# A change to a kernel

A Trainium2 kernel in raw Bass. Each change is traced through the code before it is run; then its result is given, and at the end why.

## The kernel

This version passes the check below. Parts that the changes do not touch are left out, as marked.

~~~python
from contextlib import ExitStack
import concourse.bass as bass
from concourse import mybir
F32 = mybir.dt.float32
BF16 = mybir.dt.bfloat16
F16 = mybir.dt.float16
I32 = mybir.dt.int32
ALU = mybir.AluOpType
ACT = mybir.ActivationFunctionType
AX_X = mybir.AxisListType.X
# ... lines 11 to 16 stand in the diff
SG = 4
DW = 3
CHUNK_W = 16
HBATCH = 4
HTILE = 4
# ... lines 22 to 28 left out
SETW = 33
def ceil_div(a, b):
    return (a + b - 1) // b
def gnn_program(nc, x, src, dst, typ, rel, msg_w, msg_b, upd_w, upd_b, gate_w, gate_b,
                W1l, b1l, W1r, W2l, b2l, W2r, out):
    N, D = x.shape
    E = src.shape[0]
    NREL = rel.shape[0]
    C = D // 4
    DH = D // P
    assert D == 256
    NB = ceil_div(N, P)
# ... lines 41 to 43 left out
    EFULL = E // P
    EREM = E - EFULL * P
    NG = ceil_div(NCH, GC)
    EB = ceil_div(NG * GC, P)
    RK = next(k for k in range(ceil_div(NREL, P), NREL + 1) if NREL % k == 0)
    RP = NREL // RK
# ... lines 50 to 55 left out
    SGC = SG * GC
    SGW = 8 * ceil_div(int(SGC * P * N / E) + 24, 8)
# ... lines 58 to 64 stand in the diff
    SLOPE = GC * P * N / E
    SLACK = ceil_div(3 * int(E ** 0.5) * N, E)
# ... lines 67 to 73 stand in the diff
    table_rel = nc.dram_tensor("table_relations", (NREL, RW), F32, kind="Internal").ap()
    counts = nc.dram_tensor("edge_counts", (WD * DW, P, NB, SGW), BF16, kind="Internal").ap()
    tables = [nc.dram_tensor(f"table_h{k}", (N, D), F32, kind="Internal").ap() for k in (1, 2, 3)]
    with ExitStack() as ctx:
        def sem(name):
            return ctx.enter_context(nc.semaphore(name))
        def sb(name, shape, dt=F32, scope=None):
            return (scope or ctx).enter_context(nc.sbuf_tensor(name, shape, dt))
        bank = [ctx.enter_context(nc.psum_tensor(f"bank{i}", [P, 512], F32)) for i in range(8)]
# ... lines 83 to 85 left out
        agg = arena[:, 0:DH * AGGW].rearrange("p (h n) -> p h n", h=DH)
# ... lines 87 to 89 left out
        row_w = {"block_rows": max(NB * TW, sum(pass0_w.values())), "rel_parts": RK * 3 * RW // 2, "seg_row": AGGW}
# ... lines 91 to 93 left out
        def lent_rows(name, rows=P, widths=pass0_w):
            at = sum(w for n, w in list(widths.items())[:list(widths).index(name)])
            return rows_arena[0:rows, at:at + widths[name]]
        type_idx = sb("type_idx", [P, EB * P], I32)
        src_idx = sb("src_idx", [P, EB * P], I32)
        dst_f = sb("dst_f", [P, EB * P])
        dst_local = sb("dst_local", [P, NG * GC])
        base0 = sb("base0", [P, NG])
        base_cur = sb("base_cur", [P, NG])
        base_int = sb("base_int", [1, NG], I32)
        base_step = sb("base_step", [P, 1])
# ... lines 105 to 111 stand in the diff
        ddst = sb("ddst", [P, NB])
        s_sum = sb("s_sum", [P, NB])
# ... lines 114 to 124 left out
        seg_row = lent_rows("seg_row", SETW, row_w)
        pick = sb("pick", [SETW, 2], F32, pass0)
        setup = ExitStack()
        def lent(name, rows=P):
            at = sum(w for n, w in list(arena_w.items())[:list(arena_w).index(name)])
# ... lines 130 to 231 left out
        with nc.Block() as block:
# ... lines 233 to 252 left out
            def _(act):
# ... lines 254 to 273 left out
                for i, n in enumerate(w_order):
                    act.wait_ge(s_wT, i + 1)
                    ps = turned_bank[:, :]
# ... lines 277 to 289 left out
            def _(pool):
                done = [0]
                def step(ins):
                    done[0] += 1
                    ins.then_inc(s_pool, 1)
                    pool.wait_ge(s_pool, done[0])
                pool.memset(x_rows[:, NB - 1, :], 0.0).then_inc(s_x_pad, 1)
                step(pool.memset(ident[:], 0.0))
                step(pool.affine_select(out=ident[:], in_=ident[:], compare_op=ALU.not_equal, fill=1.0,
                                        base=0, pattern=[[-1, P]], channel_multiplier=1))
                pool.memset(ones[:], 1.0).then_inc(s_const, 1)
                pool.iota(iota_b[:], pattern=[[1, P]], base=0, channel_multiplier=0,
# ... lines 302 to 308 stand in the diff
                pool.iota(least[:, 0, :], pattern=[[1, NG]], base=0, channel_multiplier=0,
                          allow_small_or_imprecise_dtypes=True).then_inc(s_const, 1)
                pool.wait_ge(s_w, 16 * n_w_dmas)
                for a, n in enumerate(("msg", "upd")):
# ... lines 313 to 319 left out
                    pool.sem_inc(s_K, 1)
# ... lines 321 to 351 left out
            def _(dve):
                done = [0]
                def step(ins):
                    done[0] += 1
                    ins.then_inc(s_v, 1)
                    dve.wait_ge(s_v, done[0])
# ... lines 358 to 375 left out
                def window_base():
# ... lines 377 to 380 left out
                    dve.sem_inc(s_first_cp, 1)
                    step(dve.tensor_scalar(least[:, 1, :], least[:, 0, :], SLOPE, -float(SLACK), ALU.mult, ALU.add))
                    step(dve.tensor_scalar(least[:, 2, :], least[:, 1, :], 2.0 * SLACK, None, ALU.add))
                    step(dve.tensor_tensor(least[:, 0, :], base0[0:1, :], least[:, 1, :], ALU.is_lt))
                    step(dve.tensor_tensor(least[:, 1, :], base0[0:1, :], least[:, 2, :], ALU.is_gt))
# ... lines 386 to 400 stand in the diff
                    step(dve.scalar_tensor_tensor(out=src_dst_key[:], in0=idx_f[:, 1, C0:C0 + NDP], scalar=float(CHUNK_W),
                                                  in1=from_first, op0=ALU.mult, op1=ALU.add))
# ... lines 403 to 520 left out
        def pass0_tiles():
            return (lent_rows("types_i", RP).bitcast(I32).rearrange("p (r e) -> p r e", r=TYPES),
                    lent_rows("types_h", RP).bitcast(F16).rearrange("p (r e) -> p r e", r=2),
                    lent_rows("type_hot", RP).bitcast(BF16).rearrange("p (r k e) -> p r k e", r=2, k=RK),
                    lent_rows("msg").rearrange("p (r c f) -> p r c f", r=2, c=GC))
        def edge_pass(k):
# ... lines 527 to 530 left out
            with ExitStack() as tmp, ExitStack() as rctx:
                def lsem(name):
                    return rctx.enter_context(nc.semaphore(f"{name}_{k}"))
# ... lines 534 to 538 left out
                s_hot_d = lsem("s_hotd")
                s_seg = lsem("s_seg")
                s_add = lsem("s_add")
                s_free = lsem("s_free")
# ... lines 543 to 568 left out
                with nc.Fori(0, rounds) as _round:
                    with nc.Block() as block:
# ... lines 571 to 615 left out
                        def _(dve):
                            dve.tensor_tensor(dst_local[:, :].rearrange("p (g c) -> p g c", c=GC),
                                              dst_f[:, 0:NG * GC].rearrange("p (g c) -> p g c", c=GC),
                                              base_cur[:, :].unsqueeze(2).to_broadcast([P, NG, GC]),
                                              ALU.subtract).then_inc(s_base, 1)
                            dve.tensor_copy(base_int[:, :], base_cur[0:1, :]).then_inc(s_base, 1)
                            if first:
                                dve.memset(types_i, 0).then_inc(s_init, 1)
                                dve.memset(msg, 0.0).then_inc(s_base, 1)
                                dve.wait_ge(s_base, 3)
                                dve.memset(msg[:, :, :, D + SETW - 1], 1.0).then_inc(s_base, 1)
                            dve.wait_ge(s_base, 4 if first else 2)
                            def type_hots(g):
                                dve.wait_ge(s_types_h, g + 1)
# ... lines 630 to 635 left out
                            def window_hots(g):
# ... lines 637 to 643 stand in the diff
                            def messages(g):
                                dve.wait_ge(s_rows[g % ring], rows_full(g))
                                if g >= 2:
                                    dve.wait_ge(s_seg, g - 1)
# ... lines 648 to 652 left out
                                dve.wait_ge(s_msg, GC * g + chunks_of(g))
                                dve.sem_inc(s_free, 1)
                            def add_window(g):
                                dve.wait_ge(s_seg, g + 1)
                                if g >= 1:
                                    dve.wait_ge(s_add, g)
                                at = dve.value_load(base_int[0:1, g:g + 1], min_val=0, max_val=N - 1)
                                ps = seg_bank[g % 2][:, 0:DH * WINDOW].rearrange("p (h w) -> p h w", h=DH)
                                if first:
                                    dst_row = seg_row[:, bass.ds(at, WINDOW)]
                                    dve.tensor_tensor(dst_row, dst_row,
                                                      seg_bank[g % 2][0:SETW, DH * WINDOW:(DH + 1) * WINDOW], ALU.add)
                                dst_cols = agg[:, :, bass.ds(at, WINDOW)]
                                dve.tensor_tensor(dst_cols, dst_cols, ps, ALU.add).then_inc(s_add, 1)
# ... lines 667 to 763 left out
        def node_stage(k):
# ... lines 765 to 768 left out
            with ExitStack() as tmp:
                def lsem(name):
                    stage_sems.append(tmp.enter_context(nc.semaphore(f"{name}_n{k}")))
                    return stage_sems[-1]
# ... lines 773 to 847 left out
                        def step(ins):
                            track(ins)
                            dve.wait_ge(s_c, done[0])
# ... lines 851 to 871 left out
                                step(dve.scalar_tensor_tensor(out=vec[:, b % 2, :], in0=bias["msg"][:, :],
                                                              scalar=s_sum[:, b:b + 1], in1=ps,
                                                              op0=ALU.mult, op1=ALU.add))
# ... lines 875 to 983 left out
        def one_round_layer(k):
            first, final = k == 0, k == 3
            norm = first or final
            ring = RING0 if first else RING
# ... lines 988 to 992 left out
            groups = NG if first else G0
# ... lines 994 to 1012 stand in the diff
                return P if order[j] < NFULL else NREM
            def counts_at(slot):
# ... lines 1015 to 1018 left out
            assert all(a + 2 < t for a, t in zip(split_slot, split_step))
# ... lines 1020 to 1025 stand in the diff
            with ExitStack() as tmp:
                layer_sems = []
# ... lines 1028 to 1048 stand in the diff
                    s_types = [lsem(f"s_types{i}") for i in range(TYPES)]
                    s_types_h, s_type_hot, s_rel_mm, s_msg = (lsem(n) for n in ("s_typesh", "s_typehot", "s_relmm", "s_msg"))
# ... lines 1051 to 1054 left out
                    s_count_out = [lsem(f"s_count_out{i}") for i in range(COUNT_BUFS)]
                    s_rdeg, s_ddst, s_vT, s_vT_cp, s_o = (
# ... lines 1057 to 1062 stand in the diff
                    hT = sb(f"fhT{k}", [P, 2, D], F32, tmp)
                    parts = (lent_rows("parts", P, split_w).bitcast(BF16)
# ... lines 1065 to 1068 left out
                    s_batch = [lsem(f"s_batch{i}") for i in range(2)]
                    s_tile = [lsem(f"s_tile{i}") for i in range(ATILES)]
# ... lines 1071 to 1078 stand in the diff
                    return work[:, j % WORK, :]
                def tile_of(u):
# ... lines 1081 to 1084 left out
                with nc.Block() as block:
                    @block.gpsimd
# ... lines 1087 to 1093 stand in the diff
                                    out=rows[:, g % ring, c, :], out_offset=None, in_=table[:, :],
                                    in_offset=bass.IndirectOffsetOnAxis(ap=src_idx[:, col:col + 1], axis=0),
                                ).then_inc(s_rows[g % ring], 16)
                            for i, c in enumerate(pool_rel(g)):
# ... lines 1098 to 1101 left out
                                ).then_inc(s_rows[g % ring], 16)
                    @block.sync
                    def _(sp):
# ... lines 1105 to 1114 stand in the diff
                            n, b = rows_of(j), order[j]
                            sp.dma_start(h_in[0:n, j % HB, :], table[b * P:b * P + n, :]).then_inc(s_h[j % HB], 16)
# ... lines 1117 to 1186 left out
                    @block.scalar
                    def _(act):
# ... lines 1189 to 1195 stand in the diff
                                        act.copy(types_h[:, g % 2, :], types_i[:, g % TYPES, :]).then_inc(s_types_h, 1)
                            if not first:
                                for i, (b, n) in enumerate(batches_h):
                                    half = h_batch[:, i % 2, 0:n, :]
                                    if s == split_slot[i]:
                                        act.wait_ge(s_batch[i % 2], 16 * sum(batch_dmas(q) for q in range(i % 2, i + 1, 2)))
                                        act.copy(parts[:, b:b + n, 0, :], half).then_inc(s_part1, 1)
                                    if s == split_slot[i] + 1:
                                        act.wait_ge(s_rest, i + 1)
                                        act.copy(parts[:, b:b + n, 1, :], half).then_inc(s_part2, 1)
                                for j in at(s, -1):
# ... lines 1207 to 1209 left out
                                    act.copy(hT[:, j % 2, :], bank[6][:, 0:D]).then_inc(s_hT_cp, 1)
                            if first:
# ... lines 1212 to 1214 left out
                                for b in at(s, 3):
# ... lines 1216 to 1218 left out
                                    act.copy(vT[:, b % 2, :], bank[7][:, 0:D]).then_inc(s_vT_cp, 1)
# ... lines 1220 to 1223 left out
                            else:
# ... lines 1225 to 1230 stand in the diff
                        def track(ins):
                            done[0] += 1
                            ins.then_inc(s_c, 1)
                        def step(ins):
                            track(ins)
                            dve.wait_ge(s_c, done[0])
# ... lines 1237 to 1267 stand in the diff
                            if g >= 2:
                                dve.wait_ge(s_seg, g - 1)
                            for c in range(chunks_of(g)):
# ... lines 1271 to 1276 left out
                                dve.tensor_tensor(msg[:, g % 2, c, 0:D + 1], relation,
# ... lines 1278 to 1295 stand in the diff
                            dve.tensor_scalar(lo_hot[:, i % 2, :], iota_b[:, :], src_lo[:, i:i + 1], None, ALU.is_equal)
                            dve.tensor_scalar(key_hot[:, i % 2, :], iota_key[:, :], src_dst_key[:, i:i + 1], None,
                                              ALU.is_equal).then_inc(s_count_hot, 1)
                        def count_add(i):
# ... lines 1300 to 1306 left out
                            at_col = dve.value_load(chunk_at[0:1, i:i + 1], min_val=0, max_val=SGW - CHUNK_W)
# ... lines 1308 to 1315 left out
                        def split_rest(i):
# ... lines 1317 to 1319 left out
                            dve.tensor_tensor(half, half, parts[:, b:b + n, 0, :], ALU.subtract).then_inc(s_rest, 1)
                        def split_last(i):
# ... lines 1322 to 1324 left out
                            dve.tensor_tensor(parts[:, b:b + n, 2, :], h_batch[:, i % 2, 0:n, :],
# ... lines 1326 to 1332 stand in the diff
                                for h in range(DH):
                                    cols = agg[:, h, bass.ds(at_col, SGW)]
# ... lines 1335 to 1337 left out
                            dve.sem_inc(s_dense_added, 1)
# ... lines 1339 to 1343 left out
                        def clear(b):
# ... lines 1345 to 1351 stand in the diff
                                if b >= 2:
                                    dve.wait_ge(s_vT, b - 1)
                                step(dve.scalar_tensor_tensor(out=vec[:, b % 2, :], in0=bias["msg"][:, :],
                                                              scalar=s_sum[:, b:b + 1], in1=ps,
                                                              op0=ALU.mult, op1=ALU.add))
                                dve.scalar_tensor_tensor(out=vec[:, b % 2, :], in0=vec[:, b % 2, :],
                                                         scalar=ddst[:, b:b + 1], in1=node_tile(b),
                                                         op0=ALU.mult, op1=ALU.add).then_inc(s_take, 1)
# ... lines 1360 to 1377 left out
                        def give(b):
# ... lines 1379 to 1381 left out
                            dve.sem_inc(s_y, 1)
# ... lines 1383 to 1388 left out
                        def normalise(b):
                            dve.wait_ge(s_std, b + 1)
                            dve.tensor_scalar(node_tile(b), node_tile(b), mv[:, b, 0:1], rstd[:, 1, b:b + 1],
                                              ALU.subtract, ALU.mult).then_inc(s_ready, 1)
                        if first:
                            for g in range(min(2, NG)):
                                type_hots(g)
                            for i in counts_at(0):
# ... lines 1397 to 1405 stand in the diff
                                if s + 2 < NG:
# ... lines 1407 to 1409 left out
                                for i in counts_at(s):
# ... lines 1411 to 1418 stand in the diff
                                for i in range(len(batches_h)):
                                    if split_slot[i] + 1 == s:
# ... lines 1421 to 1428 stand in the diff
                                for b in at(s, 2):
# ... lines 1430 to 1445 left out
                    def _(pe):
                        def relations(g):
                            pe.wait_ge(s_type_hot, g + 1)
                            for c in range(chunks_of(g)):
# ... lines 1450 to 1452 left out
                                if r >= 2:
                                    before, chunk = made[r - 2]
# ... lines 1455 to 1486 stand in the diff
                                pe.wait_ge(s_counted, i)
                            for h, (lo, hi) in enumerate(halves):
# ... lines 1489 to 1516 left out
                        def z_product(j):
                            pe.wait_ge(s_hT_cp, j + 1)
                            if j >= 1:
                                pe.wait_ge(s_take, j)
                            for h in range(DH):
                                last = pe.matmul(bank[7][:, 0:D], hT[:, j % 2, h * P:(h + 1) * P], wT[Wr][:, h, :],
                                                 start=(h == 0), stop=(h == DH - 1))
# ... lines 1524 to 1544 stand in the diff
                            pe.wait_ge(s_take, b + 1)
# ... lines 1546 to 1559 left out
                        for s in range(slots):
                            if first:
                                if s < NG:
# ... lines 1563 to 1568 stand in the diff
                                    product(b)
                                for b in at(s, 3):
                                    turn(b)
# ... lines 1572 to 1581 stand in the diff
                                    if unit_slot[u] == s:
# ... lines 1583 to 1599 left out
def kernel(**inputs):
# ... lines 1601 to 1606 left out
    for name in _INS:
        a = _np.ascontiguousarray(inputs[name])
        arrays[f"in_{name}_dram"] = a
        args.append(nc.dram_tensor(f"in_{name}_dram", a.shape, _mybir.dt.from_np(a.dtype), kind="ExternalInput").ap())
# ... lines 1611 to 1614 left out
~~~

## The check

Each version is built for the chip and then run in the instruction-level simulator with its race detector on. The run must end, and the outputs must be finite and agree with the reference within bounds. A version can fail by a data race, a semaphore race, a deadlock, NaN or inf, wrong values, a read of memory that it has not written, or a refusal by the build. The simulator fills memory that was never written with NaN and refuses most reads of bytes that still belong to an earlier tile. The race detector takes semaphore waits and drains, with what follows from them, as order. Queue order serves between TensorE's matmuls and transposes, except in the row-tile case below; on another engine it does not order a compute instruction's write after an earlier compute instruction's read, whatever the distance. It also counts as data races, when nothing orders them, two engines on one PSUM bank and 32-partition quadrant, reads included; two matmuls from different row tiles of one tiling mode into one bank and quadrant; and two Pool instructions in which different Q7 cores both read or both write the same 16 partitions, the cores being counted from each operand's start partition. A wait on an engine's compute instruction covers its earlier compute instructions. Most reads of SBUF or PSUM bytes last written under another tensor's name are refused, padding included.

## Change 1, to the kernel above

~~~diff
--- before.py
+++ after.py
@@ -11,6 +11,8 @@
 P = 128
 WINDOW = 48
 GC = 4
+GW = 3
+WIDE = 128
 TYPES = 3
 POOL_REL = ((0, 1),)
 RING0, RING = 4, 4
@@ -58,7 +60,7 @@
     HH = ceil_div(NB, 2)
     TPW = ceil_div(NB, HTILE)
     assert G0 > 0 and DW * SGW <= 512 and HH * CHUNK_W <= 512 and NG + NDP <= 508
-    AGGW = NB * P + max(WINDOW, SGW)
+    AGGW = NB * P + max(WINDOW, WIDE, SGW)
     TW = D + 4
     RW = D + 2
     assert N < PAD_DST and EB <= 8 and NB <= 128
@@ -67,7 +69,7 @@
     def first_dst_at_least(g):
         return int(SLOPE * g - SLACK) - 1
     def dst_below(g):
-        return int(SLOPE * g + SLACK) + 2 + WINDOW
+        return int(SLOPE * g + SLACK) + 2 + WIDE
     def chunks_of(g):
         return min(GC, NCH - GC * g)
     table0 = nc.dram_tensor("table_scaled_x", (N, TW), F32, kind="Internal").ap()
@@ -105,7 +107,7 @@
         rounds_int = sb("rounds_int", [1, 1], I32)
         ident = sb("ident", [P, P])
         ones = sb("ones", [P, P])
-        iota_w = sb("iota_w", [P, WINDOW])
+        iota_w = sb("iota_w", [P, WIDE])
         wT = {n: sb(f"wT_{n}", [P, DH, D]) for n in ("msg", "upd", "W1l", "W1r", "W2l", "W2r")}
         bias = {n: sb(f"bias_{n}", [P, D]) for n in ("msg", "upd", "b1l", "b2l")}
         rdeg = sb("rdeg", [P, NB])
@@ -302,7 +304,7 @@
                           allow_small_or_imprecise_dtypes=True).then_inc(s_const, 1)
                 pool.iota(iota_key_f, pattern=[[1, NB * CHUNK_W]], base=0, channel_multiplier=0,
                           allow_small_or_imprecise_dtypes=True).then_inc(s_const, 1)
-                pool.iota(iota_w[:], pattern=[[1, WINDOW]], base=0, channel_multiplier=0,
+                pool.iota(iota_w[:], pattern=[[1, WIDE]], base=0, channel_multiplier=0,
                           allow_small_or_imprecise_dtypes=True).then_inc(s_const, 1)
                 pool.iota(type_id[:], pattern=[[RP, RK]], base=0, channel_multiplier=1,
                           allow_small_or_imprecise_dtypes=True).then_inc(s_const, 1)
@@ -386,15 +388,20 @@
                     step(dve.tensor_tensor(least[:, 0, :], least[:, 0, :], least[:, 1, :], ALU.add))
                     step(dve.tensor_reduce(small[0:1, 3:4], least[:, 0, :], AX_X, ALU.add))
                     local = dst_local[:, :]
-                    step(dve.tensor_tensor(local.rearrange("p (g c) -> p g c", c=GC),
-                                           dst_f[:, 0:NG * GC].rearrange("p (g c) -> p g c", c=GC),
-                                           base0[:, :].unsqueeze(2).to_broadcast([P, NG, GC]), ALU.subtract))
+                    for g0, n in ((0, NG // GW * GW), (NG // GW * GW, NG % GW)):
+                        if n:
+                            per = min(n, GW)
+                            span = slice(g0 * GC, (g0 + n) * GC)
+                            step(dve.tensor_tensor(local[:, span].rearrange("p (w c) -> p w c", c=per * GC),
+                                                   dst_f[:, span].rearrange("p (w c) -> p w c", c=per * GC),
+                                                   base0[:, g0:g0 + n:per].unsqueeze(2)
+                                                   .to_broadcast([P, n // per, per * GC]), ALU.subtract))
                     real = [(P, 0, EFULL)] + ([(EREM, EFULL, EFULL + 1)] if EREM else [])
                     for rows, c0, c1 in real:
                         if c1 > c0:
                             dve.tensor_scalar(outside[0:rows, 0, c0:c1], local[0:rows, c0:c1], 0.0, None, ALU.is_lt)
                             step(dve.tensor_scalar(outside[0:rows, 1, c0:c1], local[0:rows, c0:c1],
-                                                   float(WINDOW - 1), None, ALU.is_gt))
+                                                   float(WIDE - 1), None, ALU.is_gt))
                     step(dve.tensor_reduce(small[:, 0:1], outside[:, :, :].rearrange("p a c -> p (a c)"), AX_X, ALU.add))
                     from_first = outside[:, 0, 0:NDP]
                     step(dve.tensor_tensor(from_first, dst_f[:, C0:C0 + NDP], chunk_first[:], ALU.subtract))
@@ -637,7 +644,7 @@
                                 if g >= 2:
                                     dve.wait_ge(s_seg, g - 1)
                                 dve.tensor_tensor(hot[:, g % 2, :, :],
-                                                  iota_w[:, :].unsqueeze(1).to_broadcast([P, GC, WINDOW]),
+                                                  iota_w[:, 0:WINDOW].unsqueeze(1).to_broadcast([P, GC, WINDOW]),
                                                   dst_local[:, g * GC:(g + 1) * GC].unsqueeze(2)
                                                   .to_broadcast([P, GC, WINDOW]),
                                                   ALU.is_equal).then_inc(s_hot_d, 1)
@@ -994,19 +1001,25 @@
             units = 0 if first else WD * NB
             unit_slot = [3 + u * (groups - 3 - EARLY) // units for u in range(units)]
             added_slot = [unit_slot[NB * (w + 1) - 1] for w in range(0 if first else WD)]
-            last_group, last_dense = [], []
+            windows = ceil_div(groups, GW)
+            def last_quad(w):
+                return min(groups, GW * (w + 1)) - 1
+            TURN = 2 if first else 1
+            def turned_at(slot):
+                return [w for w in range(windows) if last_quad(w) + TURN == slot]
+            last_window, last_dense = [], []
             for b in range(NB):
-                last_group.append(max([g for g in range(groups) if first_dst_at_least(g) < P * (b + 1)
-                                       and (first or dst_below(g) > P * b)], default=-1))
+                last_window.append(max([w for w in range(windows) if first_dst_at_least(GW * w) < P * (b + 1)
+                                        and (first or dst_below(GW * w) > P * b)], default=-1))
                 last_dense.append(max([w for w in range(len(added_slot)) if
                                        first_dst_at_least(G0 + SG * DW * w) < P * (b + 1)], default=-1))
-            ready = [max(last_group[b] + 2, added_slot[last_dense[b]] + 1 if last_dense[b] >= 0 else 0) for b in range(NB)]
+            ready = [max(last_quad(last_window[b]) + TURN + 1 if last_window[b] >= 0 else 0, added_slot[last_dense[b]] + 1 if last_dense[b] >= 0 else 0) for b in range(NB)]
             order = sorted(range(NB), key=lambda b: (ready[b], b))
             start = []
             for j, b in enumerate(order):
                 start.append(max([ready[b]] + ([start[j - 1] + 1 + first] if j else []) +
                                  ([start[j - WORK] + 10] if j >= WORK and norm else [])))
-            slots = max(start[-1] + 8, groups + 2)
+            slots = max(start[-1] + 8, groups + TURN)
             def at(slot, after):
                 return [j for j in range(NB) if start[j] + after == slot]
             def rows_of(j):
@@ -1020,6 +1033,8 @@
             batches_h = [(b, min(HBATCH, NB - b)) for b in range(0, NB, HBATCH)]
             def pool_rel(g):
                 return [c for c in POOL_REL[g % len(POOL_REL)] if c < chunks_of(g)] if first else []
+            def made_edges(g):
+                return min(E, (GC * g + len(pool_rel(g))) * P), min(E, (GC * g + chunks_of(g)) * P)
             made = [(g, c) for g in range(NG) for c in range(chunks_of(g)) if c not in pool_rel(g)] if first else []
             def products(g):
                 return sum(chunks_of(i) - len(pool_rel(i)) for i in range(g))
@@ -1028,21 +1043,33 @@
                 def lsem(name):
                     layer_sems.append(tmp.enter_context(nc.semaphore(f"{name}_f{k}")))
                     return layer_sems[-1]
-                hot = sb(f"fhot{k}", [P, 2, GC, WINDOW], F32, tmp)
                 stats = sb(f"fstats{k}", [P, 2, 6], F32, tmp)
                 mv = sb(f"fmv{k}", [P, NB, 2], F32, tmp)
                 rstd = sb(f"frstd{k}", [P, 2, NB], F32, tmp)
                 work = sb(f"work{k}", [P, WORK, D], F32, tmp)
                 s_rows = [lsem(f"s_rows{i}") for i in range(ring)]
-                s_start, s_hot_d, s_seg, s_add, s_free = (lsem(n) for n in ("s_start", "s_hotd", "s_seg", "s_add", "s_free"))
+                s_start, s_hot_d, s_seg, s_add, s_free, s_evac, s_turned = (
+                    lsem(n) for n in ("s_start", "s_hotd", "s_seg", "s_add", "s_free", "s_evac", "s_turned"))
+                window_sum = dst_f[:, 0:2 * (D + 2)].rearrange("p (r f) -> p r f", r=2)
                 s_c, s_a, s_take, s_y, s_var, s_std, s_ready = (
                     lsem(n) for n in ("s_c", "s_a", "s_take", "s_y", "s_var", "s_std", "s_ready"))
                 s_work = [lsem(f"s_work{i}") for i in range(WORK)] if norm else []
                 s_store = [lsem(f"s_store{i}") for i in range(WORK)]
                 if first:
-                    rows = lent_rows("rows").rearrange("p (r c f) -> p r c f", r=ring, c=GC)
-                    rel_rows = lent_rows("rel_rows").rearrange("p (r c f) -> p r c f", r=ring, c=max(map(len, POOL_REL)))
-                    types_i, types_h, type_hot, msg = pass0_tiles()
+                    made_w = max(GC - len(i) for i in POOL_REL) * P
+                    fast_w = {"rows": ring * GC * TW, "rel_rows": ring * max(map(len, POOL_REL)) * RW,
+                              "msg": 2 * GC * (D + 2), "hot": 2 * GC * WIDE, "types_i": TYPES * made_w,
+                              "types_h": made_w, "type_hot": RK * made_w}
+                    assert sum(fast_w.values()) <= row_w["block_rows"]
+                    rows = lent_rows("rows", P, fast_w).rearrange("p (r c f) -> p r c f", r=ring, c=GC)
+                    rel_rows = (lent_rows("rel_rows", P, fast_w)
+                                .rearrange("p (r c f) -> p r c f", r=ring, c=max(map(len, POOL_REL))))
+                    msg = lent_rows("msg", P, fast_w).rearrange("p (r c f) -> p r c f", r=2, c=GC)
+                    hot = lent_rows("hot", P, fast_w).rearrange("p (r c w) -> p r c w", r=2, c=GC)
+                    types_i = lent_rows("types_i", RP, fast_w).bitcast(I32).rearrange("p (r e) -> p r e", r=TYPES)
+                    types_h = lent_rows("types_h", RP, fast_w).bitcast(F16).rearrange("p (r e) -> p r e", r=2)
+                    type_hot = (lent_rows("type_hot", RP, fast_w).bitcast(BF16)
+                                .rearrange("p (r k e) -> p r k e", r=2, k=RK))
                     vec = sb("fvec", [P, 2, D], F32, tmp)
                     vT = sb("fvT", [P, 2, D], F32, tmp)
                     degs = sb("fdegs", [P, NB], F32, tmp)
@@ -1057,6 +1084,7 @@
                         lsem(n) for n in ("s_rdeg", "s_ddst", "s_vT", "s_vTcp", "s_o"))
                 else:
                     rows = sb(f"frows{k}", [P, ring, GC, width], F32, tmp)
+                    hot = sb(f"fhot{k}", [P, 2, GC, WIDE], F32, tmp)
                     Wr, bl = ("W1r", "b1l") if k == 1 else ("W2r", "b2l")
                     HB = 2
                     h_in = sb(f"fh_in{k}", [P, HB, D], F32, tmp)
@@ -1071,8 +1099,10 @@
                     s_hT, s_hT_cp, s_z = (lsem(n) for n in ("s_hT", "s_hTcp", "s_z"))
                     s_part1, s_rest, s_part2, s_parts, s_tile_used, s_dense_added = (
                         lsem(n) for n in ("s_part1", "s_rest", "s_part2", "s_parts", "s_tile_used", "s_dense_added"))
-                seg_bank = [bank[4], bank[5]]
-                sum_bank = [bank[6], bank[6]] if first else [bank[0], bank[1]]
+                seg_bank = [bank[4], bank[4]] if first else [bank[4], bank[5]]
+                turned = bank[5][:, 0:3 * P] if first else bank[1][:, 0:2 * P]
+                sum_cols = D + 2 if first else D
+                sum_bank = bank[6] if first else bank[0]
                 def rows_full(g):
                     return 16 * sum(chunks_of(i) + len(pool_rel(i)) for i in range(g % ring, g + 1, ring))
                 def node_tile(j):
@@ -1087,7 +1117,7 @@
                     def _(pool):
                         for g in range(groups):
                             if g >= ring:
-                                pool.wait_ge(s_free, g - ring + 1)
+                                pool.wait_ge(s_free if first else s_seg, g - ring + 1)
                             for c in range(chunks_of(g)):
                                 col = g * GC + c
                                 pool.indirect_dma_start(
@@ -1105,10 +1135,12 @@
                         def load_types(g):
                             if g >= TYPES:
                                 sp.wait_ge(s_types_h, g - TYPES + 1)
-                            n = min(GC * P, E - g * GC * P)
-                            sp.dma_start(types_i[:, g % TYPES, 0:n],
-                                         typ[g * GC * P:g * GC * P + n].rearrange("(a e) -> a e", a=1)
-                                         .to_broadcast([RP, n])).then_inc(s_types[g % TYPES], 16)
+                            lo, hi = made_edges(g)
+                            if lo == hi:
+                                return
+                            sp.dma_start(types_i[:, g % TYPES, 0:hi - lo],
+                                         typ[lo:hi].rearrange("(a e) -> a e", a=1)
+                                         .to_broadcast([RP, hi - lo])).then_inc(s_types[g % TYPES], 16)
                         def load_h(j):
                             if j >= HB:
                                 sp.wait_ge(s_hT, j - HB + 1)
@@ -1189,7 +1221,7 @@
                         for s in range(slots):
                             if first and s < NG:
                                 for g in ([0, 1, 2] if s == 0 else [s + 2]):
-                                    if g < NG:
+                                    if g < NG and made_edges(g)[0] < made_edges(g)[1]:
                                         act.wait_ge(s_types[g % TYPES], 16 * (g // TYPES + 1))
                                         if g >= 2:
                                             act.wait_ge(s_type_hot, g - 1)
@@ -1225,6 +1257,12 @@
                                 for b in at(s, 1):
                                     act.wait_ge(s_y, b + 1)
                                     act.activation(node_tile(b), node_tile(b), ACT.Relu).then_inc(s_ready, 1)
+                            for w in turned_at(s + 1):
+                                act.wait_ge(s_seg, last_quad(w) + 1)
+                                if w >= 2:
+                                    act.wait_ge(s_turned, w - 1)
+                                act.copy(window_sum[:, w % 2, 0:sum_cols],
+                                         seg_bank[w % 2][:, 0:sum_cols]).then_inc(s_evac, 1)
                     @block.vector
                     def _(dve):
                         done = [0]
@@ -1237,31 +1275,31 @@
                         if first:
                             dve.memset(types_i, 0)
                             step(dve.memset(msg, 0.0))
-                            step(dve.memset(msg[:, :, :, D + SETW - 1], 1.0))
+                            step(dve.memset(msg[:, :, :, D + 1], 1.0))
                             dve.memset(work[:], 0.0).then_inc(s_start, 1)
                         else:
                             step(dve.memset(h_in[:], 0.0))
                             step(dve.memset(h_batch, 0.0))
                             dve.memset(work[:], 0.0).then_inc(s_start, 1)
                         def type_hots(g):
-                            lo, hi = len(pool_rel(g)) * P, chunks_of(g) * P
-                            dve.wait_ge(s_types_h, g + 1)
+                            n = (chunks_of(g) - len(pool_rel(g))) * P
                             if g >= 2:
                                 dve.wait_ge(s_rel_mm, products(g - 1))
-                            if lo == hi:
+                            if n == 0:
                                 dve.sem_inc(s_type_hot, 1)
                                 return
+                            dve.wait_ge(s_types_h, g + 1)
                             for kk in range(RK):
-                                last = dve.tensor_scalar(type_hot[:, g % 2, kk, lo:hi], types_h[:, g % 2, lo:hi],
+                                last = dve.tensor_scalar(type_hot[:, g % 2, kk, 0:n], types_h[:, g % 2, 0:n],
                                                          type_id[:, kk:kk + 1], None, ALU.is_equal)
                             last.then_inc(s_type_hot, 1)
                         def window_hots(g):
                             if g >= 2:
                                 dve.wait_ge(s_seg, g - 1)
                             dve.tensor_tensor(hot[:, g % 2, :, :],
-                                              iota_w[:, :].unsqueeze(1).to_broadcast([P, GC, WINDOW]),
+                                              iota_w[:, :].unsqueeze(1).to_broadcast([P, GC, WIDE]),
                                               dst_local[:, g * GC:(g + 1) * GC].unsqueeze(2)
-                                              .to_broadcast([P, GC, WINDOW]),
+                                              .to_broadcast([P, GC, WIDE]),
                                               ALU.is_equal).then_inc(s_hot_d, 1)
                         def messages(g):
                             dve.wait_ge(s_rows[g % ring], rows_full(g))
@@ -1278,18 +1316,19 @@
                                                   rows[:, g % ring, c, 0:D + 1], ALU.mult).then_inc(s_msg, 1)
                             dve.wait_ge(s_msg, GC * g + chunks_of(g))
                             dve.sem_inc(s_free, 1)
-                        def add_window(g):
-                            at_col = dve.value_load(base_int[0:1, g:g + 1], min_val=0, max_val=N - 1)
-                            dve.wait_ge(s_seg, g + 1)
-                            if g >= 1:
-                                dve.wait_ge(s_add, g)
-                            ps = seg_bank[g % 2][:, 0:DH * WINDOW].rearrange("p (h w) -> p h w", h=DH)
+                        def add_window(w):
+                            at_col = dve.value_load(base_int[0:1, GW * w:GW * w + 1], min_val=0, max_val=N - 1)
+                            dve.wait_ge(s_turned, w + 1)
+                            if w >= 1:
+                                dve.wait_ge(s_add, w)
                             if first:
-                                dst_row = seg_row[:, bass.ds(at_col, WINDOW)]
-                                dve.tensor_tensor(dst_row, dst_row,
-                                                  seg_bank[g % 2][0:SETW, DH * WINDOW:(DH + 1) * WINDOW], ALU.add)
-                            dst_cols = agg[:, :, bass.ds(at_col, WINDOW)]
-                            dve.tensor_tensor(dst_cols, dst_cols, ps, ALU.add).then_inc(s_add, 1)
+                                dst_row = seg_row[0:2, bass.ds(at_col, WIDE)]
+                                dve.tensor_tensor(dst_row, dst_row, turned[0:2, DH * P:(DH + 1) * P], ALU.add)
+                            dst_cols = agg[:, :, bass.ds(at_col, WIDE)]
+                            dve.tensor_tensor(dst_cols, dst_cols,
+                                              turned[:, 0:DH * P].rearrange("p (h w) -> p h w", h=DH),
+                                              ALU.add).then_inc(s_add, 1)
+                            windows_now[0] = w + 1
                         def count_hots(i):
                             if i >= 2:
                                 dve.wait_ge(s_count, i - 1)
@@ -1326,7 +1365,8 @@
                                               parts[:, b:b + n, 1, :], ALU.subtract).then_inc(s_parts, 1)
                         def add_dense(w):
                             dve.wait_ge(s_tile_used, (w + 1) * TPW)
-                            dve.wait_ge(s_add, min(s_now[0], groups))
+                            if windows_now[0]:
+                                dve.wait_ge(s_add, windows_now[0])
                             for q in range(DW):
                                 g = G0 + SG * (DW * w + q)
                                 at_col = dve.value_load(base_int[0:1, g:g + 1], min_val=0, max_val=N - 1)
@@ -1345,7 +1385,7 @@
                             dve.memset(agg[:, :, b * P:(b + 1) * P], 0.0)
                         def take(b):
                             dve.wait_ge(s_a, b + 1)
-                            ps = sum_bank[b % 2][:, 0:D]
+                            ps = sum_bank[:, 0:D]
                             if first:
                                 dve.wait_ge(s_ddst, b + 1)
                                 dve.wait_ge(s_work[b % WORK], 16 * (b // WORK + 1))
@@ -1397,9 +1437,8 @@
                                 count_hots(i)
                         else:
                             window_hots(0)
-                        s_now = [0]
+                        windows_now = [0]
                         for s in range(slots):
-                            s_now[0] = s + 1
                             if first:
                                 if s < NG:
                                     messages(s)
@@ -1411,8 +1450,8 @@
                                     count_add(i)
                                 for i in counts_at(s + 1):
                                     count_hots(i)
-                                if 1 <= s <= NG:
-                                    add_window(s - 1)
+                                for w in turned_at(s):
+                                    add_window(w)
                             else:
                                 if s + 1 < groups:
                                     window_hots(s + 1)
@@ -1421,8 +1460,8 @@
                                         split_rest(i)
                                     if split_slot[i] + 2 == s:
                                         split_last(i)
-                                if s < groups:
-                                    add_window(s)
+                                for w in turned_at(s):
+                                    add_window(w)
                                 if s in added_slot:
                                     add_dense(added_slot.index(s))
                             if first:
@@ -1455,32 +1494,40 @@
                                     pe.wait_ge(s_msg, GC * before + chunk + 1)
                                 for kk in range(RK):
                                     for part in range(3):
+                                        at = (c - len(pool_rel(g))) * P
                                         last = pe.matmul(bank[r % 2][:, 0:D + 1],
-                                                         type_hot[:, g % 2, kk, c * P:(c + 1) * P],
+                                                         type_hot[:, g % 2, kk, at:at + P],
                                                          rel_parts[:, kk, part, 0:D + 1],
                                                          start=(kk == 0 and part == 0),
                                                          stop=(kk == RK - 1 and part == 2))
                                 last.then_inc(s_rel_mm, 1)
                         def sums(g):
-                            n = chunks_of(g)
+                            n, w = chunks_of(g), g // GW
                             pe.wait_ge(s_hot_d, g + 1)
-                            if g >= 2:
-                                pe.wait_ge(s_add, g - 1)
+                            free_of = w if first else w - 1
+                            if g % GW == 0 and free_of >= 1:
+                                pe.wait_ge(s_evac, free_of)
                             if first:
                                 pe.wait_ge(s_msg, GC * g + n)
                             else:
                                 pe.wait_ge(s_rows[g % ring], rows_full(g))
                             data = msg[:, g % 2] if first else rows[:, g % ring]
-                            for h in range(DH + first):
-                                lo, hi = (h * P, (h + 1) * P) if h < DH else (D, D + SETW)
-                                for c in range(n):
-                                    last = pe.matmul(seg_bank[g % 2][0:hi - lo, h * WINDOW:(h + 1) * WINDOW],
-                                                     data[:, c, lo:hi], hot[:, g % 2, c, :],
-                                                     start=(c == 0), stop=(c == n - 1))
+                            for c in range(n):
+                                last = pe.matmul(seg_bank[w % 2][:, 0:sum_cols], hot[:, g % 2, c, :],
+                                                 data[:, c, 0:sum_cols], start=(g % GW == 0 and c == 0),
+                                                 stop=(g == last_quad(w) and c == n - 1))
                             last.then_inc(s_seg, 1)
-                        def free(g):
-                            pe.wait_ge(s_seg, g + 1)
-                            pe.sem_inc(s_free, 1)
+                        def turn_window(w):
+                            pe.wait_ge(s_evac, w + 1)
+                            if w >= 1:
+                                pe.wait_ge(s_add, w)
+                            for h in range(DH):
+                                last = pe.transpose(turned[:, h * P:(h + 1) * P],
+                                                    window_sum[:, w % 2, h * P:(h + 1) * P], ident[:])
+                            if first:
+                                last = pe.transpose(turned[0:2, DH * P:(DH + 1) * P],
+                                                    window_sum[:, w % 2, D:D + 2], ident[:])
+                            last.then_inc(s_turned, 1)
                         def count_product(i):
                             pe.wait_ge(s_count_hot, i + 1)
                             if i:
@@ -1524,21 +1571,20 @@
                             last.then_inc(s_z, 1)
                         def product(j):
                             b = order[j]
-                            if last_group[b] >= 0:
-                                pe.wait_ge(s_add, last_group[b] + 1)
+                            if last_window[b] >= 0:
+                                pe.wait_ge(s_add, last_window[b] + 1)
                             if last_dense[b] >= 0:
                                 pe.wait_ge(s_dense_added, last_dense[b] + 1)
                             if first:
                                 if j >= 1:
                                     pe.wait_ge(s_rdeg, j)
                                     pe.wait_ge(s_take, j)
-                                pe.matmul(bank[6][:, D:D + 2], seg_row[:, b * P:(b + 1) * P], pick[:, :],
+                                pe.matmul(bank[6][:, D:D + 2], seg_row[0:2, b * P:(b + 1) * P], ident[0:2, 0:2],
                                           start=True, stop=True)
-                            before = j if first else j - 1
-                            if before >= 1:
-                                pe.wait_ge(s_take, before)
+                            if j >= 1:
+                                pe.wait_ge(s_take, j)
                             for h in range(DH):
-                                last = pe.matmul(sum_bank[j % 2][:, 0:D], agg[:, h, b * P:(b + 1) * P],
+                                last = pe.matmul(sum_bank[:, 0:D], agg[:, h, b * P:(b + 1) * P],
                                                  wT[Wl][:, h, :], start=(h == 0), stop=(h == DH - 1))
                             last.then_inc(s_a, 1)
                         def turn(b):
@@ -1563,6 +1609,8 @@
                                     relations(s)
                                     for i in counts_at(s):
                                         count_product(i)
+                                for w in turned_at(s):
+                                    turn_window(w)
                                 if 1 <= s <= NG:
                                     sums(s - 1)
                                 for b in at(s, 0):
@@ -1572,10 +1620,10 @@
                                 for b in at(s, 4):
                                     update(b)
                             else:
-                                if 1 <= s <= groups:
-                                    free(s - 1)
                                 for j in at(s, -1):
                                     z_turn(j)
+                                for w in turned_at(s):
+                                    turn_window(w)
                                 if s < groups:
                                     sums(s)
                                 for u in range(units):
~~~

### Trace

1. Hunks in order.
 - GW=3 and WIDE=128 are new.
 - AGGW takes max with WIDE; `dst_below` uses WIDE; iota_w grows 48→128 columns, and its Pool iota with it.
 - Setup: dst_local is relative to the base of the first group of each three; the fit test becomes 0..127.
 - edge_pass: iota_w is sliced to 0:WINDOW.
 - one_round_layer: windows, `last_quad`, `turned_at`, TURN (2 first, 1 later), `ready`, `slots`, `made_edges`.
 - Tiles: hot moves to rows_arena in the first layer and is [P,2,4,128] later; `fast_w` re-lays rows_arena; window_sum is a view of dst_f; s_evac and s_turned are new.
 - Banks: first layer seg 4, turned 5, sum 6; later seg 4/5, turned 1, sum 0.
 - Pool waits s_seg in later layers. SP and ACT load and copy only made edges. ACT evacuates the windows.
 - DVE: msg ones column at D+1, compact type_hot, add_window per window, add_dense waits on windows_now.
 - PE: sums swaps operands and accumulates over three groups; turn_window is new; free(g) goes; product uses seg_row[0:2] and ident[0:2,0:2].

2. Setup window. For NG=8: the first range is groups 0..5, per 3, `base0[:, 0:6:3]`, two bases against 24 columns in two blocks of 12. The second is g0=6, n=2, one base for 8 columns. With NG%3==0 the second is skipped. add_window(w) uses `base_int[0:1, GW * w:GW * w + 1]`, the same group. Could three groups overflow 128? `DW * SGW <= 512` gives SGW ≤ 168, hence 2048·N/E below about 145 and 1536·N/E below about 109. An overflow is counted in `outside`, as before; edge_pass recomputes dst_local from base_cur.

3. Bounds. Highest start N-1, width 128: the end is at most NB*P+127, inside AGGW by `max(WINDOW, WIDE, SGW)`. The zeroing lines for those padding columns are left out; the added values there are zero because hot matches no real node.

4. rows_arena. made_w=256. Sum: rows 4160, rel_rows 4·2·258=2064, msg 2064, hot 1024, types_i 768, types_h 256, type_hot 256·RK. The line `assert sum(fast_w.values()) <= row_w["block_rows"]` guards it. With a 289-wide msg and 512-wide types the old layout comes to about 10584+512·RK against 10336+256·RK, so the assert should hold. Bitcasts: 256 F32 = 512 F16 = 2×256; 256·RK F32 = 512·RK BF16 = 2×RK×256. They match.

5. First writes under the new layout. types_i and msg are memset before s_start; hot is written whole by DVE before s_hot_d; rows come from the gathers. msg column D+1 is set to 1.0 after the stepped memset, while the message writes end at D. So all 258 columns read by sums are written.

6. Made edges. Full g: lo=(4g+2)·128, hi=(4g+4)·128, 256 types, stored from 0. PE reads at (c-2)·128, c=2,3. Last group with one chunk: pool_rel=[0], lo==hi, SP returns, ACT skips, DVE takes `n == 0`. All three conditions agree, and only the last group can be empty, so the TYPES counts hold. The name `at` in relations is local to that function and does not replace the slot function elsewhere.

7. First-layer PSUM, window 0: sums(0) starts with start=True over 258 columns, 1032 bytes, one bank; sums(1), sums(2) add. s_seg=3. ACT at the end of slot 3 waits s_seg≥3, copies, s_evac=1. PE slot 4: turn_window(0) waits s_evac≥1; then sums(3), w=1, waits `s_evac` ≥1. Bank 4 is never shared in time. A middle window w=4 waits s_evac≥4: all of window 3 is out. Is any group left unstarted? Its first group always has g%3==0, so has_written is cleared once per window.

8. Later layers: seg alternates 4/5; window 2 waits s_evac≥1, so bank 4 is evacuated. Window 1 waits for nothing, on bank 5, which is untouched. turned is bank 1, formerly half of sum_bank, so the other stages shown do not use it. The single sum bank 0: product(j) waits s_take≥j, take(j-1) read.

9. window_sum. ACT's copy w≥2 waits s_turned≥w-1, i.e. window w-2 transposed. turn_window(w) waits s_add≥w, so DVE has read bank 5 (or 1) for w-1. add_window waits s_turned≥w+1. Each reader and writer pair is closed by a completion count. Transposes give [128 features,128 nodes] and [2,128]; 384 columns fit one bank. They never accumulate.

10. Is dst_f wide enough? 2·258=516 columns, against EB·128. EB must be at least 5, i.e. more than 65536 edge slots in whole groups. E is not printed; EB ≤ 8 permits 5 to 8. This remains open. Later reads of dst_f appear only in setup and edge_pass on the shown lines; the choice between paths is left out.

11. Deadlock, first layer: ACT end of slot Q+1 needs PE sums(Q), slot Q+1; that needs DVE messages(Q), slot Q. PE turn at slot Q+2 precedes sums(Q+1); DVE messages(Q+2) in slot Q+2 needs s_seg≥Q+1, from PE slot Q+1. Then add_window in DVE slot Q+2 follows the turn. Products begin at Q+3. No backward edge. Later layers: ACT evacuates at the end of slot Q after sums(Q); the turn is at Q+1 before sums(Q+1); add_window is in slot Q+1; window_hots(Q+2) needs only sums(Q). Last window: first layer turn at slot groups+1 < slots=groups+2; later at groups < groups+1.

12. Removed waits. free(g) fed Pool; `s_free if first else s_seg` replaces it with completion of the matmuls that read rows. Per-group s_add waits are replaced by s_evac. add_dense waits `windows_now[0]`, set in program order, so it covers every issued window add. With zero there is no earlier add to cover.

13. Products. last_window takes the greatest window whose lower bound is below P·(b+1); later windows start at or beyond that column, so clear(b) and PE reads stay disjoint from them. seg_row rows 0 and 1 hold the scale sum and degree; a K=2 matmul with the 2×2 identity returns them as columns D, D+1. Row 1's initial zeroing is unseen, but seg_row is lent with all SETW rows.

14. Space: later hot grows 2560 bytes and iota_w 320 bytes per partition; the total cannot be formed. Forecast: no race, cycle or value fault follows from the printed lines. The riskiest access is ACT's write of window_sum over dst_f, ordered by `act.wait_ge(s_turned, w - 1)`; its width and the SBUF total leave a build refusal as the main alternative. A pass is expected.

Verdict before the run: it passes the check (chance of passing: 75 in 100).

### Result

The version passed the check. It also gave the right result on a Trainium2 chip.

## Why change 1 passed

A near version failed with a data race:

~~~text
PsumBankConflict: PSUM bank conflict (core 0): Activation READ(bank6) and the earlier PE WRITE(bank6) both use PSUM bank 6, partitions 0-31, and nothing orders them: the earlier instruction is PE instruction #7273 and engine Activation is only synchronized with PE instructions through #7271.
Prior Instruction I-31819 :  PE Matmult out=[dt.float32@bank6_set+384:[[512, 128], [1, 128]]] in=[dt.float32@ident_set:[[128, 128], [1, 128]], dt.float32@dst_f_set+386:[[896, 128], [1, 128]]] start_tensor_calc=True stop_tensor_calc=True is_transpose=True tile_size=(128, 128) tile_position=(0, 0)  update:S[s_turned_f1]++1
[cut]
~~~

From that version to this one (the hunks that bear on the fault; 2 others are left out):

~~~diff
--- before.py
+++ after.py
@@ -1101,7 +1101,7 @@
                         lsem(n) for n in ("s_part1", "s_rest", "s_part2", "s_parts", "s_tile_used", "s_dense_added"))
                 seg_bank = [bank[4], bank[4]] if first else [bank[4], bank[5]]
-                turned = bank[5][:, 0:3 * P] if first else bank[6][:, D:D + 2 * P]
+                turned = bank[5][:, 0:3 * P] if first else bank[1][:, 0:2 * P]
                 sum_cols = D + 2 if first else D
-                sum_bank = [bank[6], bank[6]] if first else [bank[0], bank[1]]
+                sum_bank = bank[6] if first else bank[0]
                 def rows_full(g):
                     return 16 * sum(chunks_of(i) + len(pool_rel(i)) for i in range(g % ring, g + 1, ring))
@@ -1386,5 +1386,5 @@
                         def take(b):
                             dve.wait_ge(s_a, b + 1)
-                            ps = sum_bank[b % 2][:, 0:D]
+                            ps = sum_bank[:, 0:D]
                             if first:
                                 dve.wait_ge(s_ddst, b + 1)
@@ -1582,9 +1582,8 @@
                                 pe.matmul(bank[6][:, D:D + 2], seg_row[0:2, b * P:(b + 1) * P], ident[0:2, 0:2],
                                           start=True, stop=True)
-                            before = j if first else j - 1
-                            if before >= 1:
-                                pe.wait_ge(s_take, before)
+                            if j >= 1:
+                                pe.wait_ge(s_take, j)
                             for h in range(DH):
-                                last = pe.matmul(sum_bank[j % 2][:, 0:D], agg[:, h, b * P:(b + 1) * P],
+                                last = pe.matmul(sum_bank[:, 0:D], agg[:, h, b * P:(b + 1) * P],
                                                  wT[Wl][:, h, :], start=(h == 0), stop=(h == DH - 1))
                             last.then_inc(s_a, 1)
~~~

The easiest place to break is the PSUM bank given to `turned` in the later layers. PE transposes the window sums there and DVE reads them back, so any other engine working in that bank would have to be ordered with both. This version uses `bank[1][:, 0:2 * P]`. On the printed lines bank 1 is free in the later layers because `sum_bank = bank[6] if first else bank[0]` moves every product there to bank 0, with `if j >= 1: pe.wait_ge(s_take, j)` making each product wait for the previous take. `turn_window` then needs only `pe.wait_ge(s_add, w)` before it overwrites bank 1.

The near version used `bank[6][:, D:D + 2 * P]`. Its message names a PE transpose writing `bank6_set+384` from `dst_f_set+386`: 384 is D+128, and 386 is 258+128, the second half of an odd window. The colliding ACT read of bank 6 is likely `act.copy(hT[:, j % 2, :], bank[6][:, 0:D])`, since the message does not print it. The columns are disjoint, but the bank is shared, and ACT was synchronised with PE only through #7271, two instructions short of #7273.

The deciding rule, that two engines on one bank and quadrant need an order, comes from the check, the message and the Trainium skill's PSUM page.

The trace in hindsight. The forecast was right. Step 8 decided it: bank 1, "formerly half of sum_bank", is unused by the other printed stages, and bank 0 is held by s_take. It did not set out ACT's use of bank 6.

Step 11 is false in "slots=groups+2". `slots` is `max(start[-1] + 8, groups + TURN)`; in the first layer the last window makes some `ready` at least groups+2, so slots is at least groups+10. The last turn still fits. Step 13 is incomplete for the later layers, where a window must also satisfy `dst_below(GW * w) > P * b`: a block above every window gets -1, and the windows then end at or before column P·b instead of starting beyond P·(b+1), so its conclusion of disjoint columns still holds.

Step 10's doubt about dst_f is settled: the message's partition step of 896 is 7·128 columns, above 516. The pass also settles the space doubt of step 14. Steps 3 and 13 rested on left-out zeroing lines, and step 4's assert on an unprinted total; the build and check passed.

To carry over. When a change gives a PSUM result a new place, list every engine that touches that bank on the same 32-partition quadrant, disjoint columns included, and find the wait that orders each pair or move the result to a bank no other stage uses.
